# A change to a kernel

A Trainium2 kernel in raw Bass. Each change is traced through the code before it is run; then its result is given, and at the end why.

## The inputs

The reference program's inputs, by name, type and shape:

~~~text
x: float32 [4, 256, 128]
ctx_1024: float32 [4, 64, 128]
g_xattn: float32 [2]
g_ffn: float32 [2]
L0_xattn_Wq: float32 [128, 128]
L0_xattn_bq: float32 [128]
L0_xattn_Wk: float32 [128, 128]
L0_xattn_bk: float32 [128]
L0_xattn_Wv: float32 [128, 128]
L0_xattn_bv: float32 [128]
L0_ffn_router_w: float32 [8, 128]
L0_ffn_w1: float32 [8, 256, 128]
L0_ffn_w2: float32 [8, 128, 256]
L1_xattn_Wq: float32 [128, 128]
L1_xattn_bq: float32 [128]
L1_xattn_Wk: float32 [128, 128]
L1_xattn_bk: float32 [128]
L1_xattn_Wv: float32 [128, 128]
L1_xattn_bv: float32 [128]
L1_xattn_Wp: float32 [128, 128]
L1_xattn_bp: float32 [128]
L1_ffn_w_gate: float32 [384, 128]
L1_ffn_w_up: float32 [384, 128]
L1_ffn_w_down: float32 [128, 384]
~~~

## The kernel

This version passes the check below. Parts that the changes do not touch are left out, as marked.

~~~python
import numpy as np
D = 128
BATCH, SEQ, CTX = 4, 256, 64
TOKENS = BATCH * SEQ
HALVES = 2
HT = TOKENS // HALVES
TILES = HT // D
BPH = BATCH // HALVES
TPB = SEQ // D
EXPERTS = 8
FC = 2
HEADS, HD = 16, 8
INTER = 384
IC = INTER // D
# ... lines 15 to 28 left out
ROW = {"bv0": 0, "bq1": 128, "bk1": 256, "bv1": 384, "bp1": 512, "g": 640}
ROW_COLS = 644
G_XATTN0, G_XATTN1, G_FFN0, G_FFN1 = 0, 1, 2, 3
def build(nc, x, packa, packb, rows, experts, lpbq, gates, out):
# ... lines 33 to 39 left out
    X = mybir.AxisListType.X
    ctx = ExitStack()
    with ctx:
        def sb(name, shape, dt=f32):
            return ctx.enter_context(nc.sbuf_tensor(name, shape, dt))
        def sem(name):
            return ctx.enter_context(nc.semaphore(name))
        bank = [ctx.enter_context(nc.psum_tensor(f"bank{i}", [128, 512], f32)) for i in range(8)]
        stream = sb("stream", [128, 3, TOKENS])
        xin, x2, x3 = (stream[:, k, :].rearrange("p (t d) -> p t d", d=D) for k in range(3))
# ... lines 50 to 59 left out
        def B(name):
            return pb[:, PB[name]:PB[name] + D]
        def R(name, n=D):
            return row[0:1, ROW[name]:ROW[name] + n]
        ident = sb("ident", [128, 128])
        ones = sb("ones", [128, 256])
        one32 = sb("one32", [128, 32])
# ... lines 67 to 72 stand in the diff
        kT = sb("kT", [128, BATCH * CTX])
        wqk = sb("wqk", [128, BATCH * CTX])
        v0 = sb("v0", [128, HALVES, D])
# ... lines 76 to 81 left out
        NUM, DEN = D, 2 * HEADS
# ... lines 83 to 87 left out
        rstd = sb("rstd", [128, HALVES, TILES])
        shift = sb("shift", [128, HALVES, TILES])
        xn = sb("xn", [128, 8, D])
        xT = sb("xT", [128, TOKENS])
# ... lines 92 to 113 left out
        NB = 4
# ... lines 115 to 121 left out
        h_hi, h_lo = buffers(high_parts, 0, NB), buffers(low_parts, 0, NB)
        w_hi, w_lo = buffers(we_hi, 0, EXPERTS), buffers(we_lo, 0, EXPERTS)
        def raw(e):
            return wexp[:, e * 512:(e + 1) * 512]
        ge, hm = buffers(hidden, 0, NB), buffers(hidden, NB, NB)
        yT = xT
        y0 = sb("y0", [128, TOKENS])
        qe, qn, qmax, inv, qeT, ao, aoT = [], [], [], [], [], [], []
        q_exp, q_soft = sb("q_exp", [128, TOKENS]), sb("q_soft", [128, TOKENS])
        gate_rows = (q_exp, q_soft)
# ... lines 132 to 141 left out
        late_rows = [t[:, :, :].rearrange("p t d -> p (t d)") for t in (xn, x4)]
# ... lines 143 to 147 left out
        wT = sb("wT", [128, 3 * IC, D])
        wT_hi = sb("wT_hi", [128, 3 * IC, D], f32r)
        wT_lo = sb("wT_lo", [128, 3 * IC, D], f32r)
# ... lines 151 to 185 left out
        x_in = [sem(f"x_in{h}") for h in range(HALVES)]
        exp_in = [sem(f"exp_in{k}") for k in range(2)]
        pa_in, pb_in, row_in, lpbq_in, out_done = map(
            sem, ("pa_in", "pb_in", "row_in", "lpbq_in", "out_done"))
        const_ready, const_late, number_ready, pool_step = map(
            sem, ("const_ready", "const_late", "number_ready", "pool_step"))
        dve_step, zero_ready, ident_ready = map(sem, ("dve_step", "zero_ready", "ident_ready"))
        kT_mm, kT_ready, v0_mm, v0_ready, g_mm, tg_ready = map(
            sem, ("kT_mm", "kT_ready", "v0_mm", "v0_ready", "g_mm", "tg_ready"))
        wqk_mm, wqk_ready, kv1_mm, k1_ready, k1_soft = map(
            sem, ("wqk_mm", "wqk_ready", "kv1_mm", "k1_ready", "k1_soft"))
        kv_mm, kv_raw_ready, kv_ready = map(sem, ("kv_mm", "kv_raw_ready", "kv_ready"))
        var_ready, rstd_ready, xn_ready, xT_mm, xT_ready = map(
            sem, ("var_ready", "rstd_ready", "xn_ready", "xT_mm", "xT_ready"))
        s_mm, s_sub, shift_ready, xn_act, pr_ready, prT_mm, prT_ready, pv_mm = map(
            sem, ("s_mm", "s_sub", "shift_ready", "xn_act", "pr_ready", "prT_mm", "prT_ready", "pv_mm"))
        xhi_ready, xlo_ready, rw_ready, lg_mm, lg_read, dm_ready, ex_ready = map(
            sem, ("xhi_ready", "xlo_ready", "rw_ready", "lg_mm", "lg_read", "dm_ready", "ex_ready"))
# ... lines 204 to 213 stand in the diff
        yT_ready, yN_mm, x3_ready = map(sem, ("yT_ready", "yN_mm", "x3_ready"))
        q_mm, q_sub, qe_ready, qeT_mm, qeT_ready, inv_ready, qn_ready = map(
            sem, ("q_mm", "q_sub", "qe_ready", "qeT_mm", "qeT_ready", "inv_ready", "qn_ready"))
        nd_mm, ao_ready, aoT_mm, aoT_ready, proj_mm, x4_ready = map(
            sem, ("nd_mm", "ao_ready", "aoT_mm", "aoT_ready", "proj_mm", "x4_ready"))
        x4T_mm, x4T_ready, wb_scale, wb_ready, wT_mm, wT_ready, wT_split = map(
            sem, ("x4T_mm", "x4T_ready", "wb_scale", "wb_ready", "wT_mm", "wT_ready", "wT_split"))
        amax_ready = {k: sem(f"amax_ready_{k}") for k in STG}
        gmax_ready = {k: sem(f"gmax_ready_{k}") for k in STG}
        mul_ready = {k: sem(f"mul_ready_{k}") for k in STG}
        xmax_mm, xmax_ready = map(sem, ("xmax_mm", "xmax_ready"))
        nx_ready, xq_ready, gu_mm, gu_ready, n3_ready = map(
# ... lines 226 to 250 stand in the diff
            return t[:, h * HT:(h + 1) * HT]
        def tiles(t, h):
            return t[:, h * TILES:(h + 1) * TILES, :]
        def by_head(t):
            return t[:, :].rearrange("p (a c) -> p a c", c=HD)
        block = ctx.enter_context(nc.Block())
        @block.sync
        def _(sp):
            xv = x.rearrange("b (t p) d -> p (b t) d", p=128)
            sp.dma_start(xin[:, 0:TILES, :], xv[:, 0:TILES, :]).then_inc(x_in[0], 16)
            sp.dma_start(pa[:, :], packa).then_inc(pa_in, 16)
            sp.dma_start(xin[:, TILES:, :], xv[:, TILES:, :]).then_inc(x_in[1], 16)
            sp.dma_start(pb[:, :], packb).then_inc(pb_in, 16)
            for k in range(2):
# ... lines 265 to 285 stand in the diff
            sp.wait_ge(out_done, 16 * HALVES)
        @block.gpsimd
        def _(pool):
# ... lines 289 to 293 left out
            def link(ins):
                pool.wait_ge(pool_step, step(ins))
            def rstd_of(n):
                pool.wait_ge(var_ready, n)
                h = (n - 1) % HALVES
                pool.tensor_tensor(rstd[:, h, :], var[:, h, :], neg_half[:, :], ALU.pow).then_inc(rstd_ready, 1)
# ... lines 300 to 326 left out
            for e in range(4, EXPERTS):
                low_weights(e)
            for b in range(BATCH):
# ... lines 330 to 339 stand in the diff
            for k in range(BPH):
                pool.wait_ge(kv_raw_ready, k + 1)
                for h in range(HALVES):
                    b = h * BPH + k
                    pool.tensor_tensor(kv[:, b, 0:D], kv_raw[:, k, h, 0:D],
                                       head_mask[:, :, :].rearrange("p a b -> p (a b)"), ALU.mult)
# ... lines 346 to 356 stand in the diff
                    pool.wait_ge(inv_ready, h * BPH + t // TPB + 1)
                    last = pool.tensor_tensor(by_head(qn[h])[:, t * HEADS:(t + 1) * HEADS, :],
                                              by_head(qe[h])[:, t * HEADS:(t + 1) * HEADS, :],
                                              r[:, t, :].unsqueeze(2).broadcast_to([128, HEADS, HD]), ALU.mult)
# ... lines 361 to 369 left out
        def _(act):
            def evac(dst, src, ready, n, done):
                act.wait_ge(ready, n)
                act.activation(dst, src, ACT.Copy).then_inc(done, 1)
            def normalise(src, n):
# ... lines 375 to 381 stand in the diff
                last.then_inc(xn_act, 1)
            def high_weights(e):
                cols = slice(0, 512 if split(e) else 256)
                act.wait_ge(exp_in[2 * e // EXPERTS], 16)
                act.activation(w_hi[e][:, cols], raw(e)[:, cols], ACT.Copy).then_inc(we_high, 1)
            act.dma_start(row[:, :], rows).then_inc(row_in, 16)
# ... lines 388 to 391 left out
            act.activation(wqk[:, :], bank[5][:, 0:256], ACT.Copy).then_inc(wqk_ready, 1)
# ... lines 393 to 411 left out
            normalise(x2, 3)
            prob_columns(1)
            act.wait_ge(k1_soft, 1)
# ... lines 415 to 433 stand in the diff
            def gate_columns(h):
# ... lines 435 to 441 stand in the diff
                k = slice(IC * c, IC * c + IC)
                act.activation(wT_hi[:, k, :], src, ACT.Copy)
# ... lines 444 to 458 stand in the diff
            gelu(6)
            gelu(7)
            first_expert(1)
            gate_columns(1)
            gelu(8)
# ... lines 464 to 486 stand in the diff
                evac(qeT[h], bank[4 + h][:, :], qeT_mm, h + 1, qeT_ready)
            for h in range(HALVES):
                evac(aoT[h], bank[4 + h][:, :], aoT_mm, h + 1, aoT_ready)
# ... lines 490 to 495 left out
            for h in range(HALVES):
                act.wait_ge(xT_mm, 7 + h)
                act.activation(half(nx, h), bank[6 + h][:, :], ACT.Copy, scale=mul["x"][:, :]).then_inc(xq_ready, 1)
# ... lines 499 to 503 left out
            for c in range(IC):
                act.activation(ng[:, c, :], gq[:, c, :], ACT.Copy, scale=mul["g"][:, :]).then_inc(ng_ready, 1)
# ... lines 506 to 509 left out
                if c > 0:
                    act.wait_ge(sg_ready, c + 1)
                    act.activation(sq[:, c, :], sg[:, c, :], ACT.Copy, scale=SIG_STEPS).then_inc(sq_ready, 1)
# ... lines 513 to 517 left out
            for c in range(1, IC):
                act.activation(n3[:, c, :], pg[:, c, :], ACT.Copy, scale=mul["p"][:, :]).then_inc(n3_ready, 1)
            act.wait_ge(mul_ready["o"], 1)
            for n in range(1, IC * HALVES):
# ... lines 522 to 524 left out
                if h == 1:
                    act.wait_ge(n4_ready, n)
                    act.activation(half(o_hi[:, c, :], h), half(n4[:, c, :], h), ACT.Copy).then_inc(ohi_ready, 1)
        @block.vector
        def _(dve):
# ... lines 530 to 534 left out
            def link(ins):
                dve.wait_ge(dve_step, step(ins))
            dve.memset(zero16[:, :], 0.0).then_inc(zero_ready, 1)
            step(dve.memset(ident[:, :], 0.0))
            link(dve.memset(one32[:, :], 1.0))
            link(dve.tensor_tensor_scan(col32[:, :], one32[:, :], one32[:, :], 0.0, ALU.add, ALU.mult))
            link(dve.transpose(prow32[:, :], col32[:, :]))
# ... lines 542 to 547 stand in the diff
                dve.wait_ge(dve_step, m)
                for t in range(TILES):
                    m = step(dve.bn_aggr(mv[:, h, t, :], stats[:, h, t, :]))
                dve.wait_ge(dve_step, m)
                dve.tensor_scalar(var[:, h, :], mv[:, h, :, 1], LN_EPS, None, ALU.add).then_inc(var_ready, 1)
            def rstd_of(n):
# ... lines 554 to 568 left out
                dve.scalar_tensor_tensor(out=rstd[:, h, :], in0=rs_q[:, :], scalar=5.0 * RS * RS, in1=y1_,
                                         op0=ALU.add, op1=ALU.mult).then_inc(rstd_ready, 1)
            def normalise(src, n):
                h = (n - 1) % HALVES
                dve.wait_ge(rstd_ready, n)
                dve.scalar_tensor_tensor(out=shift[:, h, :], in0=mv[:, h, :, 0], scalar=-1.0,
                                         in1=rstd[:, h, :], op0=ALU.mult, op1=ALU.mult).then_inc(shift_ready, 1)
                if n > 2:
                    dve.wait_ge(xT_mm, n - 2)
                for t in range(DVE_TILES[n]):
                    last = dve.tensor_scalar(xn[:, h * TILES + t, :], src[:, h * TILES + t, :],
                                             mv[:, h, t, 0:1], rstd[:, h, t:t + 1], ALU.subtract, ALU.mult)
                last.then_inc(xn_ready, 1)
# ... lines 582 to 585 left out
            def weight_scales():
                dve.wait_ge(lpbq_in, 16)
                link(dve.tensor_reduce(wb_max[:, :], wq4[:, :, :].rearrange("p c (b k) -> p (c b) k", k=QBLOCK),
                                       X, ALU.max, apply_absolute_value=True))
                link(dve.tensor_scalar(wb_s[:, :], wb_max[:, :], 1.0 / WQMAX, QMIN_SCALE, ALU.mult, ALU.max))
                step(dve.reciprocal(wb_r[:, :], wb_s[:, :]))
            def weight_rounds():
                dve.wait_ge(dve_step, steps[0])
                dve.tensor_tensor(wb_n[:, :, :], blocks(wq4), over_block(wb_r), ALU.mult).then_inc(wb_scale, 1)
# ... lines 595 to 662 left out
            def keys_less_max():
                dve.wait_ge(k1_ready, 1)
                link(dve.tensor_reduce(k1max[:, :], keys_by_head(k1), X, ALU.max))
                dve.tensor_tensor(keys_by_head(k1), keys_by_head(k1),
                                  k1max[:, :].unsqueeze(2).broadcast_to(kwide), ALU.subtract).then_inc(k1_soft, 1)
# ... lines 668 to 670 left out
            def keys_softmax(n):
                dve.wait_ge(dve_step, n)
                link(dve.reciprocal(k1max[:, :], k1sum[:, :]))
                dve.tensor_tensor(keys_by_head(k1), keys_by_head(k1e),
                                  k1max[:, :].unsqueeze(2).broadcast_to(kwide), ALU.mult).then_inc(k1_soft, 1)
# ... lines 676 to 699 left out
            top_values(0)
            normalise(x2, 4)
            gates_of(0, top_places(0))
# ... lines 703 to 726 stand in the diff
                if k == 0:
                    dve.wait_ge(y0_ready, h + 1)
                    dve.tensor_tensor(half(y0, h), half(y0, h), half(late_rows[0], h), ALU.mult).then_inc(late_gated, 1)
                else:
                    dve.wait_ge(y_done, GATED)
                    dve.tensor_tensor(half(y1, h), bank[h][:, :], half(late_rows[1], h), ALU.mult)\
                        .then_inc(late_gated, 1)
            def late_sum(h):
# ... lines 735 to 763 stand in the diff
                                         scalar=tg[:, G_FFN0:G_FFN0 + 1],
                                         in1=tiles(x2, h).rearrange("p t d -> p (t d)"),
# ... lines 766 to 775 stand in the diff
            def sums_inverted(h):
                for k in range(BPH):
                    dve.wait_ge(nd_mm, h * BPH + k + 1)
                    dve.reciprocal(inv[h][:, k * TPB:(k + 1) * TPB, :, :].rearrange("p t k a -> p t (k a)"),
                                   nd(h, k)[:, :, NUM:]).then_inc(inv_ready, 1)
            def attention(h):
                for t in range(TILES):
                    k = t // TPB
                    dve.wait_ge(inv_ready, h * BPH + k + 1)
# ... lines 785 to 789 left out
            def add_q(h, n):
                dve.wait_ge(dve_step, n)
                dve.wait_ge(qn_ready, h + 1)
                dve.tensor_tensor(ao[h], ao[h], qn[h][:, :], ALU.add).then_inc(ao_ready, 1)
            def add_linear_attention(h):
                dve.wait_ge(proj_mm, h + 1)
                dve.scalar_tensor_tensor(out=tiles(x4, h).rearrange("p t d -> p (t d)"), in0=bank[2 + h][:, :],
                                         scalar=tg[:, G_XATTN1:G_XATTN1 + 1],
                                         in1=tiles(x3, h).rearrange("p t d -> p (t d)"),
                                         op0=ALU.mult, op1=ALU.add).then_inc(x4_ready, 1)
# ... lines 800 to 810 stand in the diff
            sums_inverted(1)
            add_q(1, attention(1))
            add_linear_attention(0)
            statistics(x4, 0)
            add_linear_attention(1)
            normalise(x4, 7)
            def tokens_max(column, t):
# ... lines 818 to 828 stand in the diff
            def max_over(k, n):
                dve.wait_ge(dve_step, steps[0])
                dve.tensor_reduce(amax1[k][:, :], amax[k][:, 0:n], X, ALU.max).then_inc(amax_ready[k], 1)
# ... lines 832 to 856 left out
            dve.tensor_reduce(xmax[:, :], bank[3][0:1, 0:128], X, ALU.max).then_inc(xmax_ready, 1)
# ... lines 858 to 947 left out
            for h in range(HALVES):
                dve.wait_ge(dn_mm, h + 1)
                dve.scalar_tensor_tensor(out=half(res, h), in0=bank[6 + h][:, :], scalar=tscale[:, :],
                                         in1=half(x4T, h), op0=ALU.mult, op1=ALU.add).then_inc(res_ready, 1)
        @block.tensor
        def _(pe):
            mm = pe.matmul
# ... lines 955 to 961 stand in the diff
                return last
            def normalised(dst, n):
# ... lines 964 to 970 stand in the diff
                    last = transposes(dst, xn, h, range(DVE_TILES[n], TILES))
                last.then_inc(xT_mm, 1)
            def three(dst, whi, wlo, xh, xl, start, stop, low_ready=None):
                mm(dst, whi, xh, start=start, stop=False)
                mm(dst, wlo, xh, start=False, stop=False)
                if low_ready:
                    pe.wait_ge(*low_ready)
                return mm(dst, whi, xl, start=False, stop=stop)
            def bias_rows(dst, k):
                for part in (row_hi, row_lo):
                    mm(dst[:, :], ones_r[:, :], part[:, k, :].unsqueeze(1).broadcast_to([1, TILES, D]),
                       start=(part is row_hi), stop=False)
# ... lines 983 to 992 left out
            def score_products(h):
                s = bank[h][:, 0:TILES * CTX]
                pe.wait_ge(xT_ready, h + 1)
# ... lines 996 to 1001 left out
            def prob_columns(h):
                pe.wait_ge(pr_ready, h + 1)
                for k in range(TPB):
                    at = (1 - h) * 256 + k * D
# ... lines 1006 to 1020 left out
            mm(bank[0][:, 0:256], A("wkT", D), A("ctxT", 256), start=True, stop=True).then_inc(kT_mm, 1)
            keep_warm(7, 5)
            pe.wait_ge(kT_ready, 1)
            mm(bank[5][:, 0:256], A("wq", D), kT[:, :], start=True, stop=True).then_inc(wqk_mm, 1)
            keep_warm(7, 6)
            pe.wait_ge(ident_ready, 4)
# ... lines 1027 to 1029 left out
            mm(bank[2][:, 0:4], ones[0:1, 0:128], R("g", 4), start=True, stop=True).then_inc(g_mm, 1)
# ... lines 1031 to 1044 left out
            context_rows(bank[2][:, 0:256], B("wkT"), R("bk1")).then_inc(kv1_mm, 1)
            context_rows(bank[2][:, 256:512], B("wvT"), R("bv1")).then_inc(kv1_mm, 1)
            keep_warm(6, 6)
            prob_columns(1)
# ... lines 1049 to 1057 stand in the diff
                    if n == 0:
                        pe.wait_ge(xhi_ready, h + 1)
                        pe.wait_ge(we_split, e + 1)
                        if p >= NB:
                            pe.wait_ge(gelu_done, p - NB + 1)
                        mm(out_, w_hi[e][:, k], half(xhi, h), start=True, stop=False)
                    elif n == 1:
                        mm(out_, w_lo[e][:, k], half(xhi, h), start=False, stop=False)
# ... lines 1066 to 1073 stand in the diff
                    k = slice(h * HT + t * D, h * HT + (t + 1) * D)
                    at = t * EXPERTS
                    last = three(bank[2 + h][:, at:at + EXPERTS], xhi[:, k], xlo[:, k], rw_hi[:, :], rw_lo[:, :],
                                 True, True)
                    if t < TILES - 1:
# ... lines 1079 to 1116 stand in the diff
            def experts_to_tokens(h):
                pe.wait_ge(yT_ready, h + 1)
                for t in range(TILES):
                    last = pe.transpose(bank[4 + h][:, t * D:(t + 1) * D], half(yT, h)[:, t * D:(t + 1) * D],
                                        ident[:, :])
                last.then_inc(yN_mm, 1)
            def gate_columns(h):
                pe.wait_ge(lg_read, h + 1)
                pe.wait_ge(gate_ready, h + 1)
                for t in range(TILES):
                    last = pe.transpose(bank[2 + h][0:EXPERTS, t * D:(t + 1) * D], gate_[:, h * TILES + t, :],
                                        ident[:, :])
                last.then_inc(gateT_mm, 1)
            pe.wait_ge(exp_in[0], 16)
            first_pair(0)
# ... lines 1132 to 1148 stand in the diff
            y_first(6)
# ... lines 1150 to 1163 stand in the diff
                    rows_ = slice(k * CTX, (k + 1) * CTX)
                    for h in range(HALVES):
                        last = mm(bank[2 + k][:, h * (D + 1):(h + 1) * (D + 1)], k1[rows_, h, :], v1[rows_, h, :],
                                  start=True, stop=True)
# ... lines 1168 to 1197 stand in the diff
                    at = (t % TPB) * (NUM + DEN)
                    last = mm(nd_bank(h, t // TPB)[:, at:at + NUM + DEN], qeT[h][:, t * D:(t + 1) * D],
                              kv[:, h * BPH + t // TPB, :], start=True, stop=True)
# ... lines 1201 to 1222 left out
            pe.transpose(bank[3][0:1, 0:128], amax1["x"][:, 0:1], ident[:, :]).then_inc(xmax_mm, 1)
# ... lines 1224 to 1228 left out
            pe.wait_ge(wT_split, IC)
# ... lines 1230 to 1251 left out
def kernel(**inputs):
# ... lines 1253 to 1262 left out
    rows = np.concatenate([a["L0_xattn_bv"], a["L1_xattn_bq"], a["L1_xattn_bk"], a["L1_xattn_bv"],
# ... lines 1264 to 1276 left out
    gates = nc.dram_tensor("gates", (EXPERTS, TOKENS), _mybir.dt.float32).ap()
# ... lines 1278 to 1280 left out
~~~

## The check

Each version is built for the chip and then run in the instruction-level simulator with its race detector on. The run must end, and the outputs must be finite and agree with the reference within bounds. A version can fail by a data race, a semaphore race, a deadlock, NaN or inf, wrong values, a read of memory that it has not written, or a refusal by the build. The simulator fills memory that was never written with NaN and refuses most reads of bytes that still belong to an earlier tile. The race detector takes semaphore waits and drains, with what follows from them, as order. Queue order serves between TensorE's matmuls and transposes, except in the row-tile case below; on another engine it does not order a compute instruction's write after an earlier compute instruction's read, whatever the distance. It also counts as data races, when nothing orders them, two engines on one PSUM bank and 32-partition quadrant, reads included; two matmuls from different row tiles of one tiling mode into one bank and quadrant; and two Pool instructions in which different Q7 cores both read or both write the same 16 partitions, the cores being counted from each operand's start partition. A wait on an engine's compute instruction covers its earlier compute instructions. Most reads of SBUF or PSUM bytes last written under another tensor's name are refused, padding included.

## Change 1, to the kernel above

~~~diff
--- before.py
+++ after.py
@@ -67,6 +67,9 @@
         col32 = sb("col32", [128, 32])
         prow32 = sb("prow32", [128, 32])
         zero16 = sb("zero16", [128, 512], f16)
+        centre = sb("centre", [128, 128])
+        wqc = sb("wqc", [128, D])
+        bq_rows = sb("bq_rows", [128, D])
         head_mask = sb("head_mask", [128, HEADS, HD])
         number = sb("number", [128, EXPERTS])
         neg_half = sb("neg_half", [128, TILES])
@@ -204,10 +207,9 @@
         gate_ready, gateT_mm = map(sem, ("gate_ready", "gateT_mm"))
         gateT_ready = [sem(f"gateT_ready{h}") for h in range(HALVES)]
         gates_out = [sem(f"gates_out{h}") for h in range(HALVES)]
-        third_in = [sem(f"third_in{h}") for h in range(HALVES)]
         late_in = [sem(f"late_in{e}") for e in range(2)]
         pv_read, y0_ready, late_gated = map(sem, ("pv_read", "y0_ready", "late_gated"))
-        rows_in = [sem(f"rows_in{odd}") for odd in range(2)]
+        rows_in = [sem(f"rows_in{k}") for k in range(4)]
         we_high, we_split, z_ready = map(sem, ("we_high", "we_split", "z_ready"))
         gelu_done, gated, hi_done, lo_done, y_done = map(
             sem, ("gelu_done", "gated", "hi_done", "lo_done", "y_done"))
@@ -226,25 +228,36 @@
             sem, ("nx_ready", "xq_ready", "gu_mm", "gu_ready", "n3_ready"))
         ng_ready, sg_ready, sq_ready, nu_ready, n4_ready, ohi_ready, olo_ready = map(
             sem, ("ng_ready", "sg_ready", "sq_ready", "nu_ready", "n4_ready", "ohi_ready", "olo_ready"))
+        centre_ready, wqc_mm, wqc_ready, q_read = map(sem, ("centre_ready", "wqc_mm", "wqc_ready", "q_read"))
+        bias_in = sem("bias_in")
         dn_mm, res_ready, nx_high, ohi_dve, scale_ready = map(
             sem, ("dn_mm", "res_ready", "nx_high", "ohi_dve", "scale_ready"))
         UNITS = EXPERTS * HALVES * FC
         FIRST = HALVES * FC
         LATE = 2
         GATED = LATE * FIRST
-        NATIVE = (0, 1, EXPERTS - 1)
-        ORDER = [0, 1, 4, 5, 2, 3] + list(range(6, UNITS))
+        NATIVE = (0, 1, 2, EXPERTS - 1)
+        LAST = UNITS - 2 * FIRST
+        ORDER = [0, 1, 4, 5, 2, 3] + list(range(6, LAST))
+        ORDER += [LAST + e * FIRST + h * FC + c for h in range(HALVES) for e in range(2) for c in range(FC)]
+        UNIT = [(u // FIRST, (u // FC) % HALVES, u % FC) for u in ORDER]
+        RING = 4
         def split(e):
             return e not in NATIVE
-        def place_of(u):
-            return ORDER.index(u)
-        def split_count(u):
-            return sum(split(k // FIRST) for k in range(u + 1))
-        def slot_user(u):
-            return max((k for k in range(u % NB, u, NB) if split(k // FIRST)), default=None)
-        DVE_TILES = {1: 2, 2: 4, 3: 2, 4: 2, 5: 2, 6: 2, 7: 2, 8: 2}
+        def split_count(p):
+            return sum(split(UNIT[k][0]) for k in range(p + 1))
+        def slot_user(p):
+            return max((k for k in range(p % NB, p, NB) if split(UNIT[k][0])), default=None)
+        def pair_of(p):
+            return (p - GATED) // FC
+        PAIRS = [UNIT[p][:2] for p in range(GATED, UNITS, FC)]
+        def rows_at(k):
+            return half(gate_rows[k % RING // HALVES], k % HALVES)
+        DVE_TILES = {1: 2, 2: 4, 3: 2, 4: 2, 7: 2, 8: 2}
         def by_act(n):
-            return sum(DVE_TILES[k] < TILES for k in range(1, n + 1))
+            return sum(DVE_TILES[k] < TILES for k in DVE_TILES if k <= n)
+        def norms_to(n):
+            return sum(k <= n for k in DVE_TILES)
         def nd_bank(h, k):
             return bank[6 + h] if k == 0 else bank[h]
         def half(t, h):
@@ -265,21 +278,24 @@
                 part = slice(k * EXPERTS * 256, (k + 1) * EXPERTS * 256)
                 sp.dma_start(wexp[:, part], experts[:, part]).then_inc(exp_in[k], 16)
             sp.dma_start(wq4[:, :, :], lpbq).then_inc(lpbq_in, 16)
+            at = ROW["bq1"]
+            sp.dma_start(bq_rows[:, :], rows[0:1, at:at + D].broadcast_to([128, D])).then_inc(bias_in, 16)
             for h in range(HALVES):
                 sp.wait_ge(gateT_ready[h], 1)
                 sp.dma_start(half(gates, h), half(gateT, h)).then_inc(gates_out[h], 16)
                 sp.wait_ge(gates_out[h], 16)
-                sp.dma_start(half(gate_rows[0], h), half(gates, h)[2:3, :].broadcast_to([128, HT]))\
-                    .then_inc(third_in[h], 16)
-            for e in range(3, EXPERTS):
-                if e >= 4:
-                    sp.wait_ge(gated, (e - 3) * HALVES * FC)
-                sp.dma_start(gate_rows[e % 2][:, :], gates[e:e + 1, :].broadcast_to([128, TOKENS]))\
-                    .then_inc(rows_in[e % 2], 16)
-                if e == 3:
-                    for k in range(LATE):
-                        sp.dma_start(late_rows[k], gates[k:k + 1, :].broadcast_to([128, TOKENS]))\
-                            .then_inc(late_in[k], 16)
+                e = PAIRS[h][0]
+                sp.dma_start(rows_at(h), half(gates, h)[e:e + 1, :].broadcast_to([128, HT])).then_inc(rows_in[h], 16)
+            for k in range(HALVES, len(PAIRS)):
+                e, h = PAIRS[k]
+                if k >= RING:
+                    sp.wait_ge(gated, (k - RING + 1) * FC)
+                sp.dma_start(rows_at(k), half(gates, h)[e:e + 1, :].broadcast_to([128, HT]))\
+                    .then_inc(rows_in[k % RING], 16)
+                if k == RING - 1:
+                    for late in range(LATE):
+                        sp.dma_start(late_rows[late], gates[late:late + 1, :].broadcast_to([128, TOKENS]))\
+                            .then_inc(late_in[late], 16)
             for h in range(HALVES):
                 sp.wait_ge(res_ready, h + 1)
                 sp.dma_start(half(out, h), half(res, h)).then_inc(out_done, 16)
@@ -330,10 +346,17 @@
                 pool.tensor_tensor(kv[:, b, D + HEADS:], head_mask[:, :, 0], head_mask[:, :, 0], ALU.mult)
             pool.wait_ge(row_in, 16)
             pool.tensor_tensor(ones_r[:, :], ones[0:1, 0:128], ones[0:1, 0:128], ALU.mult)
-            for k, name in enumerate(("bq1", "bp1")):
+            for k, name in ((1, "bp1"),):
                 link(pool.tensor_tensor(row_hi[:, k, :], R(name), ones[0:1, 0:128], ALU.mult))
                 pool.tensor_tensor(row_lo[:, k, :], R(name), row_hi[:, k, :].bitcast(f32), ALU.subtract)
             pool.drain().then_inc(const_late, 1)
+            def low_columns(c):
+                pool.wait_ge(wT_ready, c + 1)
+                k = slice(IC * c, IC * c + IC)
+                pool.tensor_tensor(wT_lo[:, k, :], wT[:, k, :], wT_hi[:, k, :].bitcast(f32), ALU.subtract)\
+                    .then_inc(wT_split, 1)
+            for c in range(IC):
+                low_columns(c)
             rstd_of(5)
             rstd_of(6)
             mask = head_mask[:, :, 0]
@@ -346,11 +369,6 @@
                     pool.tensor_tensor(kv[:, b, D:D + HEADS], kv_raw[:, k, h, D:D + 1].broadcast_to([128, HEADS]), mask,
                                        ALU.mult)
             pool.drain().then_inc(kv_ready, 1)
-            for c in range(IC):
-                pool.wait_ge(wT_ready, c + 1)
-                k = slice(IC * c, IC * c + IC)
-                pool.tensor_tensor(wT_lo[:, k, :], wT[:, k, :], wT_hi[:, k, :].bitcast(f32), ALU.subtract)\
-                    .then_inc(wT_split, 1)
             for h in range(HALVES):
                 r = inv[h][:, :, 1, :]
                 for t in range(TILES):
@@ -375,7 +393,7 @@
                 h = (n - 1) % HALVES
                 if n > 2:
                     act.wait_ge(xT_mm, n - 2)
-                act.wait_ge(shift_ready, n)
+                act.wait_ge(shift_ready, norms_to(n))
                 for t in range(DVE_TILES[n], TILES):
                     last = act.activation(xn[:, h * TILES + t, :], src[:, h * TILES + t, :], ACT.Identity,
                                           bias=shift[:, h, t:t + 1], scale=rstd[:, h, t:t + 1])
@@ -415,19 +433,18 @@
             act.activation(k1e[:, :, :], k1[:, :, :], ACT.Exp).then_inc(k1_soft, 1)
             evac(half(xhi, 0), bank[0][:, :], xT_mm, 3, xhi_ready)
             act.activation(table_load[:, 0:1], row[0:1, 0:1], ACT.Gelu)
-            def gelu(u):
-                p = place_of(u)
+            def gelu(p):
                 act.wait_ge(z_ready, p + 1)
                 if NB <= p < GATED + NB:
                     act.wait_ge(y_done, p - NB + 1)
                 elif p >= GATED + NB:
                     act.wait_ge(gated, p - NB - GATED + 1)
                 act.activation(ge[p % NB][:, :], bank[4 + p % NB][:, :], ACT.Gelu).then_inc(gelu_done, 1)
-            def high(u):
-                act.wait_ge(gated, u - GATED + 1)
-                if slot_user(u) is not None:
-                    act.wait_ge(y_done, slot_user(u) + 1)
-                act.activation(h_hi[u % NB][:, :], hm[u % NB][:, :], ACT.Copy).then_inc(hi_done, 1)
+            def high(p):
+                act.wait_ge(gated, p - GATED + 1)
+                if slot_user(p) is not None:
+                    act.wait_ge(y_done, slot_user(p) + 1)
+                act.activation(h_hi[p % NB][:, :], hm[p % NB][:, :], ACT.Copy).then_inc(hi_done, 1)
             def gate_tanh(h):
                 act.wait_ge(dm_ready, h + 1)
                 act.activation(ex_[:, h, :], g2_[:, h, :], ACT.Tanh, scale=0.5).then_inc(ex_ready, 1)
@@ -435,7 +452,7 @@
                 act.wait_ge(gateT_mm, h + 1)
                 act.activation(half(gateT, h), bank[2 + h][0:EXPERTS, :], ACT.Copy).then_inc(gateT_ready[h], 1)
             def first_expert(h):
-                evac(half(y0, h), bank[h][:, :], y_done, place_of(FC * h + FC - 1) + 1, y0_ready)
+                evac(half(y0, h), bank[h][:, :], y_done, ORDER.index(FC * h + FC - 1) + 1, y0_ready)
             def weight_columns(c):
                 act.wait_ge(wT_mm, c + 1)
                 src = bank[c % 2][:, 0:IC * D].rearrange("p (c d) -> p c d", d=D)
@@ -444,15 +461,15 @@
                 act.activation(wT[:, k, :], src, ACT.Copy).then_inc(wT_ready, 1)
             gelu(0)
             gelu(1)
-            gelu(4)
-            gelu(5)
+            gelu(2)
+            gelu(3)
             gate_tanh(0)
             normalise(x2, 4)
             first_expert(0)
             evac(half(xhi, 1), bank[1][:, :], xT_mm, 4, xhi_ready)
             high_weights(3)
-            gelu(2)
-            gelu(3)
+            gelu(4)
+            gelu(5)
             gate_columns(0)
             high_weights(4)
             gate_tanh(1)
@@ -464,23 +481,24 @@
             gelu(9)
             high_weights(5)
             gelu(10)
+            gelu(11)
             high_weights(6)
-            gelu(11)
             high_weights(7)
-            for u in range(GATED, UNITS):
-                if split(u // FIRST):
-                    high(u)
-                if 2 * FIRST <= u - 2 and u + 2 < UNITS:
-                    gelu(u + 2)
-                if u in (26, 29, 30):
-                    weight_columns({26: 0, 29: 1, 30: 2}[u])
+            for p in range(GATED, UNITS):
+                if split(UNIT[p][0]):
+                    high(p)
+                if GATED + NB <= p + 2 < UNITS:
+                    gelu(p + 2)
+                if p in (26, 28, 30):
+                    weight_columns((p - 26) // 2)
+                if p == 23:
+                    evac(wqc[:, :], bank[1][:, 0:D], wqc_mm, 1, wqc_ready)
             act.activation(table_load[:, 1:2], row[0:1, 0:1], ACT.Exp)
+            for h in range(HALVES):
+                evac(half(xT, h), bank[6 + h][:, :], xT_mm, 5 + h, xT_ready)
             for k in range(BPH):
                 evac(kv_raw[:, k, :, :].rearrange("p h d -> p (h d)"), bank[2 + k][:, 0:HALVES * (D + 1)],
                      kv_mm, k + 1, kv_raw_ready)
-            for h in range(HALVES):
-                normalise(x3, 5 + h)
-                evac(half(xT, h), bank[6 + h][:, :], xT_mm, 5 + h, xT_ready)
             for h in range(HALVES):
                 act.wait_ge(q_sub, h + 1)
                 act.activation(qe[h][:, :], qe[h][:, :], ACT.Exp).then_inc(qe_ready, 1)
@@ -542,6 +560,8 @@
             for q in range(0, 128, 32):
                 dve.tensor_tensor(ident[q:q + 32, q:q + 32], col32[q:q + 32, :], prow32[q:q + 32, :], ALU.is_equal)\
                     .then_inc(ident_ready, 1)
+            dve.wait_ge(ident_ready, 4)
+            dve.tensor_scalar(centre[:, :], ident[:, :], -1.0 / D, None, ALU.add).then_inc(centre_ready, 1)
             def statistics(src, h):
                 for t in range(TILES):
                     m = step(dve.bn_stats(stats[:, h, t, :], src[:, h * TILES + t, :]))
@@ -703,24 +723,26 @@
             low_tokens(1)
             keys_sum()
             keys_softmax(steps[0])
+            weight_scales()
+            weight_rounds()
             top_values(1)
             gates_of(1, top_places(1))
-            def gate_unit(u):
-                e, h = u // FIRST, (u // FC) % HALVES
-                dve.wait_ge(gelu_done, u + 1)
-                if e == 2:
-                    dve.wait_ge(third_in[h], 16)
-                elif u % FIRST == 0:
-                    dve.wait_ge(rows_in[e % 2], 16 * ((e - 1) // 2))
-                if u >= GATED + NB:
-                    dve.wait_ge(hi_done, split_count(u - NB))
-                dve.tensor_tensor(hm[u % NB][:, :], ge[u % NB][:, :], half(gate_rows[e % 2], h), ALU.mult)\
-                    .then_inc(gated, 1)
-            def low(u):
-                dve.wait_ge(hi_done, split_count(u))
-                if slot_user(u) is not None:
-                    dve.wait_ge(y_done, slot_user(u) + 1)
-                dve.tensor_tensor(h_lo[u % NB][:, :], hm[u % NB][:, :], h_hi[u % NB][:, :].bitcast(f32),
+            def gate_unit(p):
+                k = pair_of(p)
+                dve.wait_ge(gelu_done, p + 1)
+                if UNIT[p][2] == 0:
+                    dve.wait_ge(rows_in[k % RING], 16 * (k // RING + 1))
+                if p >= GATED + NB:
+                    if split(UNIT[p - NB][0]):
+                        dve.wait_ge(hi_done, split_count(p - NB))
+                    else:
+                        dve.wait_ge(y_done, p - NB + 1)
+                dve.tensor_tensor(hm[p % NB][:, :], ge[p % NB][:, :], rows_at(k), ALU.mult).then_inc(gated, 1)
+            def low(p):
+                dve.wait_ge(hi_done, split_count(p))
+                if slot_user(p) is not None:
+                    dve.wait_ge(y_done, slot_user(p) + 1)
+                dve.tensor_tensor(h_lo[p % NB][:, :], hm[p % NB][:, :], h_hi[p % NB][:, :].bitcast(f32),
                                   ALU.subtract).then_inc(lo_done, 1)
             def late_gate(k, h):
                 dve.wait_ge(late_in[k], 16)
@@ -735,29 +757,24 @@
                 dve.wait_ge(late_gated, LATE * HALVES)
                 dve.tensor_tensor(half(y0, h), half(y0, h), half(y1, h), ALU.add).then_inc(late_gated, 1)
             gate_unit(GATED)
-            for u in range(GATED, UNITS):
-                if u + 1 < UNITS:
-                    gate_unit(u + 1)
-                if split(u // FIRST):
-                    low(u)
-                if u == 10:
-                    weight_scales()
-                elif u == 13:
-                    weight_rounds()
-                elif u == 16:
+            for p in range(GATED, UNITS):
+                if p + 1 < UNITS:
+                    gate_unit(p + 1)
+                if split(UNIT[p][0]):
+                    low(p)
+                if p == 16:
                     weight_values()
-                elif u in (18, 19):
-                    late_gate(1, u - 18)
-                elif u in (21, 22):
-                    late_gate(0, u - 21)
-                elif u in (25, 27):
-                    late_sum((u - 25) // 2)
+                elif p in (18, 19):
+                    late_gate(1, p - 18)
+                elif p in (21, 22):
+                    late_gate(0, p - 21)
+                elif p in (24, 25):
+                    late_sum(p - 24)
             def experts_sum(h):
-                dve.wait_ge(y_done, UNITS - 2 * (HALVES - 1 - h))
+                dve.wait_ge(y_done, UNITS - 2 * FC * (HALVES - 1 - h))
                 dve.wait_ge(late_gated, LATE * HALVES + h + 1)
                 dve.tensor_tensor(half(yT, h), bank[2 + h][:, :], half(y0, h), ALU.add).then_inc(yT_ready, 1)
             experts_sum(0)
-            experts_sum(1)
             def add_experts(h):
                 dve.wait_ge(yN_mm, h + 1)
                 dve.scalar_tensor_tensor(out=tiles(x3, h).rearrange("p t d -> p (t d)"), in0=bank[4 + h][:, :],
@@ -766,10 +783,19 @@
                                          op0=ALU.mult, op1=ALU.add).then_inc(x3_ready, 1)
                 dve.wait_ge(x3_ready, h + 1)
             wide = [128, TILES * HEADS, HD]
+            def q_values(h):
+                dve.wait_ge(bias_in, 16)
+                dve.wait_ge(rstd_ready, 5 + h)
+                dve.wait_ge(q_mm, h + 1)
+                for t in range(TILES):
+                    k = slice(t * D, (t + 1) * D)
+                    n = dve.scalar_tensor_tensor(out=qe[h][:, k], in0=bank[h][:, k], scalar=rstd[:, h, t:t + 1],
+                                                 in1=bq_rows[:, :], op0=ALU.mult, op1=ALU.add)
+                n.then_inc(q_read, 1)
             def q_less_max(h):
-                dve.wait_ge(q_mm, h + 1)
-                link(dve.tensor_reduce(qmax[h][:, :], by_head(bank[h]), X, ALU.max))
-                dve.tensor_tensor(by_head(qe[h]), by_head(bank[h]), qmax[h][:, :].unsqueeze(2).broadcast_to(wide),
+                dve.wait_ge(q_read, h + 1)
+                link(dve.tensor_reduce(qmax[h][:, :], by_head(qe[h]), X, ALU.max))
+                dve.tensor_tensor(by_head(qe[h]), by_head(qe[h]), qmax[h][:, :].unsqueeze(2).broadcast_to(wide),
                                   ALU.subtract).then_inc(q_sub, 1)
             def nd(h, k):
                 return nd_bank(h, k)[:, 0:TPB * (NUM + DEN)].rearrange("p (t c) -> p t c", c=NUM + DEN)
@@ -800,11 +826,11 @@
                 dve.wait_ge(x4_ready, h + 1)
             add_experts(0)
             statistics(x3, 0)
+            experts_sum(1)
             add_experts(1)
-            normalise(x3, 5)
             statistics(x3, 1)
-            normalise(x3, 6)
-            for h in range(HALVES):
+            for h in range(HALVES):
+                q_values(h)
                 q_less_max(h)
             sums_inverted(0)
             add_q(0, attention(0))
@@ -818,11 +844,11 @@
                 step(dve.tensor_reduce(amax["x"][:, column:column + 1], t.rearrange("p t d -> p (t d)"),
                                        X, ALU.max, apply_absolute_value=True))
             statistics(x4, 1)
-            dve.wait_ge(xn_ready, 7)
+            dve.wait_ge(xn_ready, norms_to(7))
             dve.wait_ge(xn_act, by_act(7))
             tokens_max(0, tiles(xn, 0))
             normalise(x4, 8)
-            dve.wait_ge(xn_ready, 8)
+            dve.wait_ge(xn_ready, norms_to(8))
             tokens_max(1, tiles(xn, 1)[:, 0:TILES // 2, :])
             dve.wait_ge(xn_act, by_act(8))
             tokens_max(2, tiles(xn, 1)[:, TILES // 2:, :])
@@ -955,7 +981,7 @@
             def keep_warm(b, n):
                 for _ in range(n):
                     mm(bank[b][:, 0:256], zero16[:, 0:128], zero16[:, 0:256], start=True, stop=True)
-            WARM_XN = {5: (7, 0), 6: (7, 0), 7: (1, 4), 8: (1, 20)}
+            WARM_XN = {7: (1, 4), 8: (1, 20)}
             def transposes(dst, src, h, which=range(TILES)):
                 for t in which:
                     last = pe.transpose(dst[:, t * 128:(t + 1) * 128], src[:, h * TILES + t, :], ident[:, :])
@@ -964,7 +990,7 @@
                 if n in WARM_XN:
                     keep_warm(*WARM_XN[n])
                 h = (n - 1) % HALVES
-                pe.wait_ge(xn_ready, n)
+                pe.wait_ge(xn_ready, norms_to(n))
                 last = transposes(dst, xn, h, range(DVE_TILES[n]))
                 if DVE_TILES[n] < TILES:
                     pe.wait_ge(xn_act, by_act(n))
@@ -1049,9 +1075,8 @@
             normalised(bank[0], 3)
             attend(1)
             keep_warm(1, 4)
-            def z_passes(u, which):
-                e, h, c = u // FIRST, (u // FC) % HALVES, u % FC
-                p = place_of(u)
+            def z_passes(p, which):
+                e, h, c = UNIT[p]
                 out_ = bank[4 + p % NB][:, :]
                 k = slice(c * D, (c + 1) * D)
                 for n in which:
@@ -1066,8 +1091,8 @@
                     else:
                         pe.wait_ge(xlo_ready, h + 1)
                         mm(out_, w_hi[e][:, k], half(xlo, h), start=False, stop=True).then_inc(z_ready, 1)
-            def z_unit(u):
-                z_passes(u, (0, 1, 2))
+            def z_unit(p):
+                z_passes(p, (0, 1, 2))
             def logits(h, beside):
                 pe.wait_ge(xlo_ready, h + 1)
                 for t in range(TILES):
@@ -1079,38 +1104,39 @@
                         z_passes(beside[t // 2], (0, 1) if t % 2 == 0 else (2,))
                 last.then_inc(lg_mm, 1)
                 z_passes(beside[1], (2,))
-            def first_pair(h):
-                for u in (FC * h, FC * h + 1):
-                    z_passes(u, (0, 1))
-                for u in (FC * h, FC * h + 1):
-                    z_passes(u, (2,))
-            def y_first(u):
-                e, h, c = u // FIRST, (u // FC) % HALVES, u % FC
+            def first_pair(p):
+                for k in (p, p + 1):
+                    z_passes(k, (0, 1))
+                for k in (p, p + 1):
+                    z_passes(k, (2,))
+            def y_first(p):
+                e, h, c = UNIT[p]
                 k = slice(256 + c * D, 256 + (c + 1) * D)
-                p = place_of(u)
                 pe.wait_ge(gelu_done, p + 1)
                 if e > 0 and c == 0:
                     pe.wait_ge(y0_ready, h + 1)
                 mm(bank[h][:, :], raw(e)[:, k], ge[p % NB][:, :], start=c == 0, stop=c == FC - 1).then_inc(y_done, 1)
-            def y_unit(u):
-                e, h, c = u // FIRST, (u // FC) % HALVES, u % FC
+            def y_unit(p):
+                e, h, c = UNIT[p]
                 k = slice(256 + c * D, 256 + (c + 1) * D)
                 start, stop = e == LATE and c == 0, e == EXPERTS - 1 and c == FC - 1
                 if start:
                     pe.wait_ge(gateT_ready[h], 1)
                 if split(e):
-                    pe.wait_ge(hi_done, split_count(u))
-                    last = three(bank[2 + h][:, :], w_hi[e][:, k], w_lo[e][:, k], h_hi[u % NB][:, :],
-                                 h_lo[u % NB][:, :], start, stop, (lo_done, split_count(u)))
+                    pe.wait_ge(hi_done, split_count(p))
+                    last = three(bank[2 + h][:, :], w_hi[e][:, k], w_lo[e][:, k], h_hi[p % NB][:, :],
+                                 h_lo[p % NB][:, :], start, stop, (lo_done, split_count(p)))
                 else:
-                    pe.wait_ge(gated, u - GATED + 1)
-                    last = mm(bank[2 + h][:, :], raw(e)[:, k], hm[u % NB][:, :], start=start, stop=stop)
+                    pe.wait_ge(gated, p - GATED + 1)
+                    last = mm(bank[2 + h][:, :], raw(e)[:, k], hm[p % NB][:, :], start=start, stop=stop)
                 last.then_inc(y_done, 1)
             def weight_columns(c):
                 pe.wait_ge(wb_ready, 1)
                 pe.wait_ge(late_gated, HALVES)
                 if c >= 2:
                     pe.wait_ge(wT_ready, c - 1)
+                if c == 1:
+                    pe.wait_ge(wqc_ready, 1)
                 for k in range(IC):
                     last = pe.transpose(bank[c % 2][:, k * D:(k + 1) * D], wb_i[:, IC * c + k, :], ident[:, :])
                 last.then_inc(wT_mm, 1)
@@ -1132,17 +1158,17 @@
             pe.wait_ge(rw_ready, 1)
             pe.wait_ge(k1_ready, 2)
             pe.wait_ge(pv_read, HALVES)
-            logits(0, (4, 5))
+            logits(0, (2, 3))
             y_first(0)
             y_first(1)
             normalised(bank[1], 4)
+            y_first(2)
+            y_first(3)
+            gate_columns(0)
+            first_pair(4)
+            logits(1, (6, 7))
             y_first(4)
             y_first(5)
-            gate_columns(0)
-            first_pair(1)
-            logits(1, (6, 7))
-            y_first(2)
-            y_first(3)
             z_unit(8)
             gate_columns(1)
             z_unit(9)
@@ -1150,14 +1176,18 @@
             y_first(7)
             z_unit(10)
             z_unit(11)
-            for u in range(GATED, UNITS):
-                if u == UNITS - 1:
+            for p in range(GATED, UNITS):
+                if p == UNITS - 3:
                     experts_to_tokens(0)
-                y_unit(u)
-                if u + NB < UNITS:
-                    z_unit(u + NB)
-                if u in (25, 28, 29):
-                    weight_columns({25: 0, 28: 1, 29: 2}[u])
+                y_unit(p)
+                if p + NB < UNITS:
+                    z_unit(p + NB)
+                if p == 22:
+                    pe.wait_ge(centre_ready, 1)
+                    pe.wait_ge(late_gated, HALVES)
+                    mm(bank[1][:, 0:D], centre[:, :], B("wqT"), start=True, stop=True).then_inc(wqc_mm, 1)
+                if p in (25, 27, 29):
+                    weight_columns((p - 25) // 2)
             def key_products():
                 pe.wait_ge(k1_soft, 3)
                 for k in range(BPH):
@@ -1168,30 +1198,28 @@
                     last.then_inc(kv_mm, 1)
             pe.wait_ge(const_late, 1)
             pe.wait_ge(wT_ready, IC)
-            for h in range(HALVES):
-                bias_rows(bank[h], 0)
             experts_to_tokens(1)
+            pe.wait_ge(x3_ready, 1)
+            transposes(bank[6], x3, 0).then_inc(xT_mm, 1)
             key_products()
-            keep_warm(6, 8)
-            for h in range(HALVES):
-                normalised(bank[6 + h], 5 + h)
+            pe.wait_ge(x3_ready, HALVES)
+            transposes(bank[7], x3, 1).then_inc(xT_mm, 1)
+            for h in range(HALVES):
                 pe.wait_ge(xT_ready, 3 + h)
                 for t in range(TILES):
-                    last = mm(bank[h][:, t * D:(t + 1) * D], half(xT, h)[:, t * D:(t + 1) * D], B("wqT"),
-                              start=False, stop=(t == TILES - 1))
+                    last = mm(bank[h][:, t * D:(t + 1) * D], half(xT, h)[:, t * D:(t + 1) * D], wqc[:, :],
+                              start=True, stop=True)
                 last.then_inc(q_mm, 1)
-            pe.wait_ge(x3_ready, HALVES)
+            pe.wait_ge(kv_raw_ready, BPH)
+            for k in range(HALVES):
+                bias_rows(bank[2 + k], 1)
+            keep_warm(5, 4)
             for h in range(HALVES):
                 pe.wait_ge(qe_ready, h + 1)
                 for t in range(TILES):
                     last = pe.transpose(bank[4 + h][:, t * D:(t + 1) * D], qe[h][:, t * D:(t + 1) * D], ident[:, :])
                 last.then_inc(qeT_mm, 1)
-                if h == 0:
-                    keep_warm(7, 3)
-                else:
-                    pe.wait_ge(kv_raw_ready, BPH)
-                    for k in range(HALVES):
-                        bias_rows(bank[2 + k], 1)
+                keep_warm(5 if h == 0 else 7, 3)
                 pe.wait_ge(kv_ready, 1)
                 pe.wait_ge(qeT_ready, h + 1)
                 for t in range(TILES):
~~~

### Trace

1. Hunks in diff order.
- New SBUF `centre`, `wqc`, `bq_rows`, each [128,128] f32.
- `third_in` goes; `rows_in` grows from 2 to 4; `centre_ready`, `wqc_mm`, `wqc_ready`, `q_read`, `bias_in` are new.
- Expert 2 becomes native. `ORDER` is regrouped at its tail and all unit functions take a position p. Gate rows become a ring of four half-rows. `DVE_TILES` loses 5 and 6.
- SP: `bq_rows` DMA and ring DMAs.
- Pool: `row_hi[:,0]` dropped, `low_columns` moved before `rstd_of(5)`.
- ACT: positions, `wqc` evacuation at p=23, `weight_columns` at 26/28/30, `normalise(x3, ..)` removed, xT evacuations before `kv_raw`.
- DVE: `centre`, weight scales and rounds earlier, `gate_unit`/`low`, `experts_sum`, `q_values`.
- PE: positions, `wqc` matmul in bank 1, x3 transposes in banks 6/7, q product, earlier bias rows in banks 2/3, warm-ups in 5/7.

2. Positions. UNITS=32, LAST=24. ORDER is 0,1,4,5,2,3,6..23, then 24,25,28,29,26,27,30,31. Positions 24..27 are experts 6 and 7 of half 0; 28..31 the same of half 1. `stop` falls at positions 27 and 31, so bank 2 closes at y_done 28. `experts_sum(0)` waits 32-4=28 and `experts_sum(1)` waits 32. `y_first` runs at 0..7 in order, so y_done is p+1 everywhere. `first_expert(1)` waits ORDER.index(3)+1=6, the second unit of expert 0, half 1. These agree.

3. Gate-row ring. PAIRS is (2,0),(2,1),(3,0),(3,1),(4,0),(4,1),(5,0),(5,1),(6,0),(7,0),(6,1),(7,1). Pairs 0..3 fill the four halves after their `gates_out`. Pair 4 goes to slot 0 after gated>=2, meaning positions 8 and 9 have read it. Pair 9 goes to slot 1 after gated>=12, when pair 5 is done. Pair 11 waits 16. Can two DMAs share a `rows_in` count? Pair 4's increment on `rows_in[0]` follows gated>=2, which follows the DVE wait for 16; its own wait is 32. Closed. The late rows read whole rows of `gates` after both `gates_out` waits.

4. `hm` reuse. Position 12 writes slot 0, last used by native position 8. The code waits `y_done` 9, the matmul that read it. Position 16 waits `split_count(12)`=1 for the ACT read. What of the DVE read in `low(12)`? `gelu_done` 17 follows z(16), issued on PE after `y_unit(12)`, which waited `lo_done` 1. Closed. Position 30 follows native 26 and waits y_done 27; 31 waits 28.

5. `h_hi`/`h_lo` reuse. `slot_user(12)` is None, `slot_user(16)`=12 gives y_done 13, and `slot_user(28)`=24 gives 25. Counts on `hi_done` and `lo_done` follow ascending split positions 12..25, 28, 29. For `ge`, `gelu(12)` waits gated 1 (position 8), and `gelu(31)` waits gated 20 (position 27).

6. Could the front end stall? PE issues z(0,1), then z(2,3) in `logits(0,(2,3))`, y 0..3, z(4,5), `logits(1,(6,7))`, y 4,5. ACT asks for gelu 0..3, then 4,5, the same order. `y_first(2)` waits `y0_ready` 1, supplied by `first_expert(0)` after y_done 2. `y_first(4)` has e=0 and uses bank 1 after half 1's xhi and xlo are ready. No cycle.

7. Could `experts_to_tokens(0)` at p=29 deadlock? It waits `yT_ready` 1, and DVE reaches `experts_sum(0)` only after its whole loop. That loop needs gelu 31, y_done 28, `hi_done` for 29 and y_done 26. z(31) is issued at PE p=27. ACT reaches `gelu(31)` at its p=29 after `weight_columns(1)`, supplied by PE at p=27. Nothing in it needs `y_unit(29)`. ACT's third columns at p=30 wait for PE p=29, after `gelu(31)`. Closed. Its output is bank 4, last z is position 28; `y_unit(28)` has waited on `hi_done`, past that gelu.

8. `wqc`. PE at p=22 waits `late_gated` 2; the first two increments are `late_gate(1, h)` at 18 and 19, the readers of banks 0 and 1. The matmul gives centre.T @ wqT, with centre = ident - 1/128 written after `ident_ready` 4. ACT evacuates at p=23, and PE has needed only gelus up to position 22 for z(26). `weight_columns(1)`, the next writer of bank 1, waits `wqc_ready`. Values: rstd times x3 times centred weight plus bias equals the old normalised product. The bias DMA reads the "bq1" columns and is covered by `bias_in`.

9. Moved q path. `transposes(bank[6], x3, 0)` follows `x3_ready` 1, and positions 30/31 released banks 6/7 through `gated`. yT aliases xT: does ACT overwrite half 0 too soon? `xT_mm` 5 is incremented after PE's `experts_to_tokens(0)` and (1), so a wait on it covers both reads. Half 1 waits 6. `xT_ready` becomes 3 and 4, as PE waits. Bank 0/1 products follow `wT_ready` 3, whose activations read those banks. Each slice is one matmul with start=True, and the PSUM page of the Trainium skill says only the bits are cleared, not the data, so slices keep their sums.

10. `q_values` has one PSUM input, an SBUF scalar and an SBUF tensor: legal. It waits `bias_in`, `rstd_ready` 5+h and `q_mm`. The in-place subtraction waits `q_read` and then the linked reduce. Rstd h=0 is rewritten for norm 7 only after DVE has waited on `q_read`. With normalise 5/6 gone, the next mv and var writes are ordered after their readers by `rstd_ready` 5 and 6, since Pool waited `var_ready`.

11. Counters. `norms_to(7)`=5 and `norms_to(8)`=6 match one `shift_ready` and one `xn_ready` per remaining call. `by_act(7)` counts 1,3,4,7 =4 and `by_act(8)` is 5. `xT_mm` still reaches 6 before 7. `xn` at norm 7 was last read by `late_gate(0, h)`; `experts_sum` waits on `late_gated` 5 and 6 cover it, and ACT follows through `shift_ready`.

12. Banks 2/3 and warm-ups. `key_products` comes after `yT_ready` 2, so both expert sums have been read. `bias_rows(bank[2+k],1)` waits `kv_raw_ready` 2, after ACT read both banks; nothing printed touches them before the projection. `keep_warm(5,..)` follows `x3_ready` 2, DVE's read of bank 5. At h=1 bank 7 is warmed after `xT_ready` 4 and before `nd_bank(1,0)` fills it. ACT evacuates xT then kv_raw, and PE produces both without needing the later q result. `low_columns` on Pool waits only for the ACT columns, which need nothing later from Pool.

13. Remaining places. Expert 2 now has only 256 columns of `w_hi`, and its y product uses `raw(2)`. The low-weight code is left out, though `high_weights` keys on `split(e)`. `weight_scales` and `weight_rounds` run earlier; `lpbq_in` covers their input, but the placement of `wb_n` is left out, so no finding rests on it. Semaphores grow by five and SBUF by 1.5 KiB.

14. Weighing: no printed line yields a fault. The riskiest moved access is ACT's overwrite of xT over yT, closed by `act.wait_ge(ready, n)` with `xT_mm` 5+h, after both token transposes on PE. The forecast is that the version passes, with some doubt from the unseen buffer placements.

Verdict before the run: it passes the check (chance of passing: 82 in 100).

### Result

The version passed the check.

## Why change 1 passed

A near version failed with a data race:

~~~text
PsumBankConflict: PSUM bank conflict (core 0): DVE READ(bank6) and the earlier PE WRITE(bank6) both use PSUM bank 6, partitions 0-31, and nothing orders them: the earlier instruction is PE instruction #354 and engine DVE is only synchronized with PE instructions through #345.
Prior Instruction I-1743 :  PE Matmult out=[dt.float32@bank6_set:[[512, 128], [1, 256]]] in=[dt.float16@zero16_set:[[512, 128], [1, 256]], dt.float16@zero16_set:[[512, 128], [1, 128]]] start_tensor_calc=True stop_tensor_calc=True tile_size=(128, 128) tile_position=(0, 0) 
[cut]
~~~

From that version to this one:

~~~diff
--- before.py
+++ after.py
@@ -826,6 +826,6 @@
                 dve.wait_ge(x4_ready, h + 1)
             add_experts(0)
+            statistics(x3, 0)
             experts_sum(1)
-            statistics(x3, 0)
             add_experts(1)
             statistics(x3, 1)
@@ -1220,5 +1220,5 @@
                     last = pe.transpose(bank[4 + h][:, t * D:(t + 1) * D], qe[h][:, t * D:(t + 1) * D], ident[:, :])
                 last.then_inc(qeT_mm, 1)
-                keep_warm(5 if h == 0 else 6, 3)
+                keep_warm(5 if h == 0 else 7, 3)
                 pe.wait_ge(kv_ready, 1)
                 pe.wait_ge(qeT_ready, h + 1)
~~~

The easiest place to break was the warm-up between the q transposes and the kv products. `nd_bank` puts half 0's sums for k=0 in bank 6, half 1's in bank 7, and the k=1 sums in banks 0 and 1. When PE reaches the warm-up for h=1, the half 0 products are issued and DVE may be reading bank 6 in `sums_inverted(0)`, after only an `nd_mm` wait. That wait covers PE up to the product it counts, not the later warm-up.

The near version warmed bank 6 there. Its message names a PE write to bank 6 from `zero16` as instruction #354, with DVE synchronized only through #345. The DVE read is likely that of `nd(0, 0)`. The rule, from the check and the PSUM page, is that two engines on one bank and quadrant need an order.

`keep_warm(5 if h == 0 else 7, 3)` prevents it. Bank 7's earlier reader, ACT's xT copy, is covered by PE's wait for `xT_ready` 4, and its next reader waits for half 1's `nd_mm`, later in PE order. Bank 5 at h=0 was last read by `add_experts(1)`, covered by `pe.wait_ge(x3_ready, HALVES)`. ACT's copy of bank 5 waits for the second `qeT_mm`. The exchange of `statistics(x3, 0)` and `experts_sum(1)` does not bear on bank 6.

On a chip. No chip run of this version is shown, and a pass in the simulator leaves that open.

The trace in hindsight. Step 12 decided it: it places the h=1 warm-up in bank 7 "after `xT_ready` 4 and before `nd_bank(1,0)` fills it", and closes bank 5 by `x3_ready` 2. It did not say why bank 6 would be unsafe at h=1. Step 14 ranked the xT over yT overwrite as riskiest; that order holds too, but it is not where the near version broke. Step 13 left the low-weight code and the placement of `wb_n` open as left-out lines; the pass settles both for the simulator only.

To carry over. When a change moves or adds filler matmuls, list for each one the other engines that may still be reading its target bank, and find the wait that covers that read; a wait on an earlier product in the same queue does not cover a filler issued after it.
